# A change to a kernel

A Trainium2 kernel in Tile. Each change is traced through the code before it is run; then its result is given, and at the end why.

## The inputs

From the reference program:

~~~python
kernel_name = 'mk_seq_preln_d1_jaxref_r4_762ed8'
~~~

The reference program's inputs, by name, type and shape:

~~~text
L0_attn_x: float32 [8, 512, 256]
L0_attn_fWin: float32 [256, 1160]
L0_attn_fconvw: float32 [4, 1, 640]
L0_attn_fconvb: float32 [640]
L0_attn_fdtb: float32 [8]
L0_attn_fAlog: float32 [8]
L0_attn_fD: float32 [8]
L0_attn_fnormw: float32 [512]
L0_attn_fWout: float32 [512, 256]
L0_attn_bWin: float32 [256, 1160]
L0_attn_bconvw: float32 [4, 1, 640]
L0_attn_bconvb: float32 [640]
L0_attn_bdtb: float32 [8]
L0_attn_bAlog: float32 [8]
L0_attn_bD: float32 [8]
L0_attn_bnormw: float32 [512]
L0_attn_bWout: float32 [512, 256]
L0_attn_Wo: float32 [512, 256]
L0_attn_bo: float32 [256]
L0_ffn_W: float32 [256, 256]
L0_ffn_b: float32 [256]
L0_ffn_V_r: float32 [256, 32]
L0_ffn_C: float32 [256, 32]
~~~

## The kernel

This version passes the check below. Parts that the changes do not touch are left out, as marked.

~~~python
from contextlib import ExitStack
import concourse.bass as bass
import concourse.tile as tile
from concourse import mybir
from concourse.masks import make_identity
from concourse._compat import with_exitstack
F32 = mybir.dt.float32
AF = mybir.ActivationFunctionType
ALU = mybir.AluOpType
PSUM = bass.MemoryType.PSUM
DRAM = bass.MemoryType.DRAM
P = 128
NB, L, DM = 8, 512, 256
NC = L // P
DI = 512
NS = 64
NH, HD = 8, 64
NK = DM // P
NBLK = DI // P
DPROJ = 2 * DI + 2 * NS + NH
XBC0, DT0 = DI, 2 * DI + 2 * NS
NSG = 2
R = 32
EPS = 1e-5
# ... lines 25 to 42 left out
):
# ... lines 44 to 46 left out
    def pin():
        for i in traced[pinned["upto"]:]:
            if i.engine in pinned:
                tc.add_manual_dep(
                    i, pinned[i.engine].name,
                    mybir.DependencyInfo(mybir.DependencyClass.NoSync, mybir.DependencyReason.DATA),
                    reason="order",
                )
            pinned[i.engine] = i
        pinned["upto"] = len(traced)
    pe, dve, act, pool, sp = nc.tensor, nc.vector, nc.scalar, nc.gpsimd, nc.sync
    const = ctx.enter_context(tc.tile_pool(name="const", bufs=1))
    dram = ctx.enter_context(tc.tile_pool(name="dram", bufs=2, space=DRAM))
    p_seed = ctx.enter_context(tc.tile_pool(name="p_seed", bufs=1, space=PSUM))
    p_proj = ctx.enter_context(tc.tile_pool(name="p_proj", bufs=3, space=PSUM))
    p_tr = ctx.enter_context(tc.tile_pool(name="p_tr", bufs=2, space=PSUM))
    p_y = ctx.enter_context(tc.tile_pool(name="p_y", bufs=2, space=PSUM))
    xin = ctx.enter_context(tc.tile_pool(name="xin", bufs=2))
    seqp = ctx.enter_context(tc.tile_pool(name="seq", bufs=2))
    small = ctx.enter_context(tc.tile_pool(name="small", bufs=2))
    convp = ctx.enter_context(tc.tile_pool(name="conv", bufs=2))
    chp = ctx.enter_context(tc.tile_pool(name="chunk", bufs=2))
    outp = ctx.enter_context(tc.tile_pool(name="outp", bufs=2))
    def ps(p, shape, name):
        return p.tile(shape, F32, name=name, tag=p.name)
    xt = {}
    def load(b, chunks=1):
        xt[b] = xin.tile([P, NC, DM], F32, name=f"x_{b}", tag="x")
        for c in range(0, NC, NC // chunks):
            cs = slice(c, c + NC // chunks)
            sp.dma_start(out=xt[b][:, cs], in_=x[b].rearrange("(c p) d -> p c d", p=P)[:, cs])
    win_sb = const.tile([P, 2, NK, DT0], F32, name="win_sb")
    wdt = const.tile([P, NK, 2, 56], F32, name="wdt")
    conv_sb = const.tile([P, 2, NBLK + 1, 5], F32, name="conv_sb")
    normw_sb = const.tile([P, 2, NBLK], F32, name="normw_sb")
    bo_sb = const.tile([P, DM], F32, name="bo_sb")
    bf_sb = const.tile([P, DM], F32, name="bf_sb")
    dcol = const.tile([P, 2, NBLK], F32, name="dcol")
    dtb_col = const.tile([P, 1], F32, name="dtb_col")
    a_col = const.tile([P, 1], F32, name="a_col")
    def load_win(d, cols):
        sp.dma_start(out=win_sb[:, d, :, cols], in_=win[d].rearrange("(k p) n -> p k n", p=P)[:, :, cols])
    load(0, NC)
    for d in range(2):
        act.dma_start(out=conv_sb[:, d], in_=conv[d].rearrange("(k p) j -> p k j", p=P))
    load_win(0, slice(XBC0, DT0))
    load(1)
    load_win(1, slice(XBC0, DT0))
    pool.memset(wdt, 0.0)
    for d in range(2):
# ... lines 97 to 100 left out
        rows = slice(d * 64, (d + 1) * 64)
# ... lines 102 to 105 left out
    wd2 = const.tile([P, NK, 32], F32, name="wd2")
# ... lines 107 to 115 left out
        for two in range(2):
# ... lines 117 to 120 left out
    ident = const.tile([P, P], F32, name="ident")
    make_identity(nc, ident)
    seed = p_seed.tile([P, NC * P], F32, name="seed")
    zeros = const.tile([P, 1], F32, name="zeros")
    pool.memset(zeros, 0.0)
    neghalf = const.tile([P, NC], F32, name="neghalf")
    pool.memset(neghalf, -0.5)
    eps_col = const.tile([P, 1], F32, name="eps_col")
    pool.memset(eps_col, EPS / P)
    upto = const.tile([P, P + 1], F32, name="upto")
    pool.memset(upto, 1.0)
    onward = const.tile([P, P + 1], F32, name="onward")
    pool.memset(onward, 1.0)
    samed = const.tile([P, P], F32, name="samed")
# ... lines 135 to 137 left out
    fold = const.tile([P, 64], F32, name="fold")
    pool.tensor_tensor(fold, ident[:, :64], ident[:, 64:], ALU.add)
    wy = const.tile([P, 2, NBLK, DM], F32, name="wy")
    wf = const.tile([P, NK, DM], F32, name="wf")
    staged = {}
    def load_weights():
        for d in range(2):
            wot = chp.tile([P, NK, DI], F32, name=f"wot{d}", tag="lam", bufs=6)
            sp.dma_start(out=wot, in_=wout_t[d].rearrange("(k p) n -> p k n", p=P))
            wo_sb = chp.tile([P, NK, DM], F32, name=f"wo_sb{d}", tag="yg", bufs=12)
            sp.dma_start(out=wo_sb, in_=wo[d * DM:(d + 1) * DM].rearrange("(k p) n -> p k n", p=P))
            staged[d] = wot, wo_sb
        wt_sb = chp.tile([P, NK, DM], F32, name="wt_sb", tag="yg", bufs=12)
        sp.dma_start(out=wt_sb, in_=w_t.rearrange("(k p) n -> p k n", p=P))
        vt_sb = outp.tile([R, DM], F32, name="vt_sb", tag="xh2")
        sp.dma_start(out=vt_sb, in_=v_t)
        ct_sb = outp.tile([R, DM], F32, name="ct_sb", tag="xh2")
# ... lines 155 to 157 left out
        sp.dma_start(out=bf_sb, in_=b_ffn.to_broadcast([P, DM]))
    def prepare_wy(d, blks, aside=False):
        wot, wo_sb = staged[d]
        pw = ps(p_y, [P, 2, DM], f"pwy_{d}_{blks[0]}")
        for j, blk in enumerate(blks):
            for k in range(NK):
                pe.matmul(
                    pw[:, j, :], lhsT=wot[:, k, blk * P:(blk + 1) * P], rhs=wo_sb[:, k, :],
                    start=(k == 0), stop=(k == NK - 1),
                )
        for j, blk in enumerate(blks):
            to, scale = wy[:, d, blk, :], normw_sb[:, d, blk:blk + 1]
            if aside:
                act.activation(to, pw[:, j, :], AF.Copy, scale=scale)
            else:
                dve.tensor_scalar(to, pw[:, j, :], scale, None, ALU.mult)
    def prepare_wf():
        wt_sb, vt_sb, ct_sb = staged["ffn"]
        for k in range(NK):
            pw = ps(p_y, [P, DM], f"pwf_{k}")
            pe.matmul(pw, lhsT=vt_sb[:, k * P:(k + 1) * P], rhs=ct_sb, start=True, stop=True)
            dve.tensor_tensor(wf[:, k, :], pw, wt_sb[:, k, :], ALU.add)
    def statistics(src, n, name, only=None, mv=None):
        if mv is None:
            mv = small.tile([P, n, 2], F32, name=f"{name}_mv", tag=f"mv{n}")
        for c in range(n) if only is None else only:
            st = small.tile([P, 6], F32, name=f"{name}_st{c}", tag="st", bufs=4)
            dve.bn_stats(st, src[:, c, :])
            dve.bn_aggr(mv[:, c, :], st)
        return mv
    def inverse(mv, n, name):
        rs = small.tile([P, n], F32, name=f"{name}_rs", tag=f"lnrs{n}")
        pool.tensor_scalar(rs, mv[:, :, 1], 1.0, EPS, ALU.mult, ALU.add)
        pool.tensor_tensor(rs, rs, neghalf[:, :n], ALU.pow)
        return rs
    def scales(mv, n, name):
        rs = inverse(mv, n, name)
        nm = small.tile([P, n], F32, name=f"{name}_nm", tag=f"lnnm{n}")
        pool.tensor_tensor(nm, mv[:, :, 0], rs, ALU.mult)
        pool.tensor_scalar(nm, nm, -1.0, None, ALU.mult)
        return rs, nm
    seq = {b: {} for b in range(NB)}
    def stats1(b, c0):
        seq[b]["mv"] = statistics(xt[b], NC, f"ln1_{b}", range(c0, c0 + 2), seq[b].get("mv"))
    def scales1(b):
        seq[b]["rsnm"] = scales(seq[b].pop("mv"), NC, f"ln1_{b}")
    def norm1(b):
        rs, nm = seq[b].pop("rsnm")
        for c in range(NC):
            act.activation(
                xt[b][:, c, :], xt[b][:, c, :], AF.Identity, bias=nm[:, c:c + 1], scale=rs[:, c:c + 1]
            )
    def turn1(b, k):
        if k == 0:
            seq[b]["xhT"] = seqp.tile([P, NK, L], F32, name=f"xhT_{b}", tag="xhT", bufs=3)
        pt = ps(p_tr, [P, L], f"pxh_{b}_{k}")
        for c in range(NC):
            pe.transpose(pt[:, c * P:(c + 1) * P], xt[b][:, c, k * P:(k + 1) * P], ident)
        act.copy(seq[b]["xhT"][:, k, :], pt)
        if k == NK - 1:
            xt.pop(b)
    def sm(name, b0, shape=(P, P), bufs=1):
        return small.tile(list(shape), F32, name=f"{name}_{b0}", tag=name, bufs=bufs)
    F, W = slice(0, 64), slice(64, P)
    def softplus_v(b0, of):
        v, e = sm("v", b0) if b0 == 0 else of, sm("e", b0)
        act.activation(v, of, AF.Identity, bias=dtb_col[:, 0:1])
        act.activation(e, v, AF.Abs)
        act.activation(e, e, AF.Exp, scale=-1.0)
        return v, e
    def steps_raw(b0):
        half = L // 2
# ... lines 230 to 238 left out
        raw = convp.tile([P, half], F32, name=f"raw_{b0}", tag="raw", bufs=1)
        act.copy(raw, pd)
        rows = sm("v", b0)
        for d in range(2):
            for n, (i, j) in enumerate(quarters):
                for c in range(NC // 2):
                    r, o = d * 64 + ((j * (NC // 2) + c) * NSG + i) * NH, 32 * n + d * NH
                    sp.dma_start(out=rows[r:r + NH, :], in_=raw[o:o + NH, c * P:(c + 1) * P])
        return rows
    def steps_direct(pd, b0, i):
        for c in range(NC // 2):
            o = 24 - (c * NSG + i) * NH
            for k in range(NK):
                for n in range(4):
                    d, j = divmod(n, 2)
                    at = (j * (NC // 2) + c) * P
                    pe.matmul(
                        pd[32 * n:32 * (n + 1), :], lhsT=wdt[:, k, d, o:o + 32],
                        rhs=seq[b0 + i]["xhT"][:, k, at:at + P],
                        start=(i == 0 and c == 0 and k == 0), stop=(i == NSG - 1 and c == NC // 2 - 1 and k == NK - 1),
                        skip_group_check=True, tile_position=(0, 32 * n),
                    )
    class Steps:
        def __init__(self, b0, v, e):
            self.b0, self.v, self.e = b0, v, e
            self.r, self.dt = (sm(k, b0) for k in ("r", "dt"))
        def ratio(m):
            pzu = ps(p_proj if m.b0 else p_tr, [P, 2, P], f"pzu_{m.b0}")
            m.z, m.u = pzu[:, 0, :], pzu[:, 1, :]
            dve.tensor_scalar(m.z, m.e, 2.0, None, ALU.add)
            dve.reciprocal(m.r, m.z)
            dve.tensor_tensor(m.e, m.e, m.r, ALU.mult)
            dve.tensor_tensor(m.u, m.e, m.e, ALU.mult)
        def series(m):
            pol, u = m.r, m.u
            dve.tensor_scalar(pol, u, 1.0 / (2 * LOG1P_TERMS - 1), None, ALU.mult)
            for j in range(LOG1P_TERMS - 2, 0, -1):
                dve.scalar_tensor_tensor(pol, pol, 1.0 / (2 * j + 1), u, ALU.add, ALU.mult)
            dve.scalar_tensor_tensor(m.z, pol, 1.0, m.e, ALU.add, ALU.mult)
            dve.tensor_scalar(m.dt, m.v, 0.0, None, ALU.max)
            dve.scalar_tensor_tensor(m.dt, m.z, 2.0, m.dt, ALU.mult, ALU.add)
            dve.tensor_scalar(m.r, m.dt, a_col[:, 0:1], -1e30, ALU.mult, ALU.max)
        def exponential(m):
            m.da = m.v
            act.activation(m.da, m.r, AF.Exp)
        def decays(m):
            da = m.da
            dve.tensor_tensor_scan(upto[:, 1:], da, zeros.to_broadcast([P, P]), 1.0, ALU.mult, ALU.add)
            dve.tensor_tensor_scan(onward[:, P - 1::-1], da[:, ::-1], zeros.to_broadcast([P, P]), 1.0, ALU.mult, ALU.add)
            dve.memset(da[F, 0:1], 0.0)
            dve.memset(da[W, P - 1:P], 0.0)
            g = {}
            g["dat"] = dram.tile([P, P], F32, name=f"dat_{m.b0}", tag="dat")
            g["dec"] = dram.tile([P, P], F32, name=f"dec_{m.b0}", tag="dec")
# ... lines 293 to 297 left out
        def weigh(m):
            wl = m.e
            pool.tensor_tensor(wl[F], onward[F, 1:], m.dt[F], ALU.mult)
            pool.tensor_tensor(wl[W], upto[W, :P], m.dt[W], ALU.mult)
            seq[m.b0]["g"]["rows"] = m.dt, wl
    def steps_last(b0):
        g = seq[b0]["g"]
        last = g["last"] = sm("last", b0, (P, 64))
        act.activation(last[F], fold[F], AF.Copy, scale=upto[F, P:])
        act.activation(last[W], fold[W], AF.Copy, scale=onward[W, 0:1])
    def steps_by_token(b0):
        g = seq[b0]["g"]
        dt, wl = g.pop("rows")
        pt = ps(p_tr, [P, 2, P], f"pdw_{b0}")
        pe.transpose(pt[:, 0, :], dt, ident)
        pe.transpose(pt[:, 1, :], wl, ident)
        g["dw"] = sm("dw", b0, (P, 2, P), bufs=2)
        act.copy(g["dw"], pt)
    def steps_total(b0):
        g = seq[b0]["g"]
        pt = ps(p_tr, [P, NC, NSG * NH], f"ptot_{b0}")
        pe.matmul(pt.rearrange("p c j -> p (c j)"), lhsT=samed, rhs=g.pop("last"), start=True, stop=True)
        g["tot"] = sm("tot", b0, (P, NC, NSG * NH), bufs=2)
        act.copy(g["tot"][F], pt[F])
        act.copy(g["tot"][W], pt[W, ::-1, :])
    class Block:
        def __init__(self, b, d, blk):
            self.b, self.d, self.blk, self.s = b, d, blk, seq[b]
        def project(self, pool_of=None):
            b, d, blk, s = self.b, self.d, self.blk, self.s
            if ("xc", d) not in s and blk < NBLK:
                s["xc", d] = seqp.tile([P, NBLK, L], F32, name=f"xc_{b}_{d}", tag="xc", bufs=4)
            c0 = XBC0 + blk * P
            pp = self.pp = ps(pool_of or p_proj, [P, L], f"pp_{b}_{d}_{blk}")
            for k in range(NK):
                pe.matmul(
                    pp, lhsT=win_sb[:, d, k, c0:c0 + P], rhs=s["xhT"][:, k, :],
                    start=(k == 0), stop=(k == NK - 1),
                )
            if blk == NBLK:
                self.acc = convp.tile([P, L], F32, name=f"acc_{b}_{d}", tag="acc")
            else:
                self.acc = s["xc", d][:, blk, :]
            self.w = conv_sb[:, d, blk, :]
        def tap(self):
            act.activation(self.acc, self.pp, AF.Identity, bias=self.w[:, 4:5], scale=self.w[:, 3:4])
        def convolve(self):
            for j in range(1, 4):
                to, of = slice(j, L), slice(0, L - j)
                if self.d:
                    to, of = of, to
                dve.scalar_tensor_tensor(
                    self.acc[:, to], self.pp[:, of], self.w[:, 3 - j:4 - j], self.acc[:, to],
                    ALU.mult, ALU.add,
                )
        def convolve_aside(self):
            for j in range(1, 4):
                to, of = slice(j, L), slice(0, L - j)
                if self.d:
                    to, of = of, to
                tmp = chp.tile([P, L], F32, name=f"tmp_{self.b}_{self.d}_{self.blk}_{j}", tag="yg", bufs=12)
                act.activation(tmp[:, to], self.pp[:, of], AF.Copy, scale=self.w[:, 3 - j:4 - j])
                pool.tensor_tensor(self.acc[:, to], self.acc[:, to], tmp[:, to], ALU.add)
        def silu(self):
            b, d, s = self.b, self.d, self.s
            if self.blk < NBLK:
                act.activation(self.acc, self.acc, AF.Silu)
                return
            if "bb" not in s:
                s["bb"] = seqp.tile([P, NC, P], F32, name=f"bb_{b}", tag="bb")
                s["cc"] = seqp.tile([P, NC, P], F32, name=f"cc_{b}", tag="cc")
            bs, cs = slice(0, NS), slice(NS, P)
            for to, rows in ((s["bb"], bs), (s["cc"], cs)):
                half = to[d * NS:(d + 1) * NS]
                act.activation(
                    half if d == 0 else half[:, ::-1, :],
                    self.acc[rows, :].rearrange("p (c t) -> p c t", c=NC), AF.Silu,
                )
    def tokenwise_b(b, pool_of=None):
        s = seq[b]
        pt = ps(pool_of or p_tr, [P, NC, P], f"pbn_{b}")
        for c in range(NC - 1):
            pe.transpose(pt[:, c, :], s["bb"][:, c, :], ident)
        s["bn"] = seqp.tile([P, NC - 1, P], F32, name=f"bn_{b}", tag="bn")
        act.copy(s["bn"], pt[:, :NC - 1, :])
    def hb(ap):
        return ap.rearrange("p (h e) -> p h e", h=NH)
    class Gates:
        def __init__(self, b, c2):
            self.s, self.name, self.pz = seq[b], f"{b}_{c2}", {}
            self.c0 = (2 * c2, NC - 2 - 2 * c2)
            self.s["gates", c2] = self
            self.sz = chp.tile([P, 2, NBLK, 2, P], F32, name=f"sz_{self.name}", tag="sz")
        def of(self, d, second):
            return self.sz[:, d, :, second, :]
        def project(self, d, half):
            cols = slice(self.c0[d] * P, (self.c0[d] + 2) * P)
            pz = self.pz[d, half] = ps(p_proj, [P, 2, 2 * P], f"pz_{self.name}_{d}_{half}")
            for j in range(2):
                blk = 2 * half + j
                for k in range(NK):
                    pe.matmul(
                        pz[:, j, :], lhsT=win_sb[:, d, k, blk * P:(blk + 1) * P],
                        rhs=self.s["xhT"][:, k, cols], start=(k == 0), stop=(k == NK - 1),
                    )
        def silu(self, d, half):
            pz = self.pz.pop((d, half))
            to = self.sz[:, d, 2 * half:2 * half + 2]
            act.activation(
                to if d == 0 else to[:, :, ::-1, :], pz.rearrange("p b (c t) -> p b c t", c=2), AF.Silu
            )
        def project_one(self, d, second):
            n = self.c0[d] + (second if d == 0 else 1 - second)
            pz = self.pz[d, second] = ps(p_proj, [P, NBLK, P], f"pz_{self.name}_{d}_{second}")
            for blk in range(NBLK):
                for k in range(NK):
                    pe.matmul(
                        pz[:, blk, :], lhsT=win_sb[:, d, k, blk * P:(blk + 1) * P],
                        rhs=self.s["xhT"][:, k, n * P:(n + 1) * P], start=(k == 0), stop=(k == NK - 1),
                    )
        def silu_one(self, d, second):
            act.activation(self.of(d, second), self.pz.pop((d, second)), AF.Silu)
    class Pair:
        def __init__(self, b, c):
            self.b, self.c, self.s = b, c, seq[b]
            self.cn = (c, NC - 1 - c)
            self.tcol = [slice(n * P, (n + 1) * P) for n in self.cn]
            self.name = f"{b}_{c}"
            self.r0 = [d * 64 + (n * NSG + self.s["i"]) * NH for d, n in enumerate(self.cn)]
            self.xdt, self.xw = {}, {}
        def tile(self, tag, shape, bufs=2, d=""):
            return chp.tile(list(shape), F32, name=f"{tag}_{self.name}_{d}", tag=tag, bufs=bufs)
        def fetch(m):
            m.lam = [m.tile("lam", (P, NH, P), 6, d) for d in range(2)]
            for d in range(2):
                sp.dma_start(out=m.lam[d].rearrange("p h t -> p (h t)"), in_=m.spread("dat", d, P))
        def fetch_dec(m):
            if m.c:
                m.dec = m.tile("dec", (P, NH, P))
                for d in range(2):
                    sp.dma_start(
                        out=m.dec[d * NS:(d + 1) * NS].rearrange("p h t -> p (h t)"),
                        in_=m.spread("dec", d, NS),
                    )
        def spread(m, key, d, rows):
            of = m.s["g"][key][m.r0[d]:m.r0[d] + NH, :]
            return of.rearrange("h t -> (h t)").unsqueeze(0).to_broadcast([rows, NH * P])
        def scale_c(m):
            if m.c:
                pool.tensor_tensor(
                    m.dec, m.dec, m.s["cc"][:, m.c, :].unsqueeze(1).to_broadcast([P, NH, P]), ALU.mult
                )
        def scan(m, d):
            for a in range(2):
                lam = m.lam[d].rearrange("p (a h) t -> p a (h t)", a=2)[:, a, :]
                sd = seed
                if d:
                    lam, sd = lam[:, ::-1], seed[:, ::-1]
                dve.tensor_tensor_scan(lam, lam, sd, 0.0, ALU.mult, ALU.add)
        def silu_x(m, d):
            x = m.s["xc", d][:, :, m.tcol[d]]
            act.activation(x, x, AF.Silu)
        def turn(m, d, pool_of=None):
            pt = ps(pool_of or p_tr, [P, DI], f"pxs_{m.name}_{d}")
            for blk in range(NBLK):
                pe.transpose(pt[:, blk * P:(blk + 1) * P], m.s["xc", d][:, blk, m.tcol[d]], ident)
            m.xw[d] = m.tile("xs", (P, DI), 4, d)
            act.copy(m.xw[d], pt)
        def scale_x(m, d):
            dw = m.s["g"]["dw"]
            cols = slice(m.r0[d], m.r0[d] + NH)
            m.xdt[d] = m.tile("xdt", (P, DI), 4, d)
            for j, to in ((0, m.xdt[d]), (1, m.xw[d])):
                if j == 0 or m.c < NC - 1:
                    pool.tensor_tensor(
                        hb(to), hb(m.xw[d]), dw[:, j, cols].unsqueeze(2).to_broadcast([P, NH, HD]), ALU.mult
                    )
        def cb(m):
            m.pcb = [ps(p_tr, [P, P], f"cb_{m.name}_{d}") for d in range(2)]
            for d in range(2):
                for u in range(2):
                    rows, us = slice(d * NS, (d + 1) * NS), slice(u * 64, (u + 1) * 64)
                    pe.matmul(
                        m.pcb[d][us, :], lhsT=m.s["bb"][rows, m.c, us], rhs=m.s["cc"][rows, m.c, :],
                        start=True, stop=True,
                    )
        def mix(m, d):
            dve.tensor_tensor(
                m.lam[d], m.lam[d], m.pcb[d].unsqueeze(1).to_broadcast([P, NH, P]), ALU.mult
            )
        def skip(m, d):
            yg = m.s["yg", d, m.cn[d]] = m.tile("yg", (P, NBLK, P), 12, d)
            for blk in range(NBLK):
                act.activation(
                    yg[:, blk, :], m.s["xc", d][:, blk, m.tcol[d]], AF.Copy, scale=dcol[:, d, blk:blk + 1]
                )
        def decay_state(m):
            if 0 < m.c < NC - 1:
                tot = m.s["g"]["tot"][:, m.c, m.s["i"] * NH:(m.s["i"] + 1) * NH]
                m.h_new = m.tile("h", (P, DI))
                pool.tensor_tensor(
                    hb(m.h_new), hb(m.s["h"]), tot.unsqueeze(2).to_broadcast([P, NH, HD]), ALU.mult
                )
        def outputs(m):
            m.py = [ps(p_y, [P, NBLK, P], f"py_{m.name}_{d}") for d in range(2)]
            def add(d, h, lhsT, rhs, first, last):
                blk, two = divmod(h, 2)
                pe.matmul(
                    m.py[d][two * HD:(two + 1) * HD, blk, :], lhsT=lhsT, rhs=rhs, start=first, stop=last,
                    skip_group_check=True,
                )
            order = [(d, 2 * blk + two) for blk in range(NBLK) for d in range(2) for two in range(2)]
            if m.c:
                for d, h in order:
                    rows = slice(d * NS, (d + 1) * NS)
                    add(d, h, m.s["h"][rows, h * HD:(h + 1) * HD], m.dec[rows, h, :], h < 2, False)
            for d in range(2):
                for h in range(NH):
                    add(d, h, m.xdt[d][:, h * HD:(h + 1) * HD], m.lam[d][:, h, :], m.c == 0 and h < 2, h >= NH - 2)
        def add_state(m):
            if m.c == NC - 1:
                return
            pst = m.pst = ps(p_proj, [P, DI], f"pst_{m.name}")
            for d in range(2):
                rows = slice(d * NS, (d + 1) * NS)
                pe.matmul(pst[rows, :], lhsT=m.s["bn"][:, m.c, rows], rhs=m.xw[d], start=True, stop=True)
        def new_state(m):
            if m.c == NC - 1:
                return
            if m.c == 0:
                m.h_new = m.tile("h", (P, DI))
                act.copy(m.h_new, m.pst)
            else:
                dve.tensor_tensor(m.h_new, m.h_new, m.pst, ALU.add)
            m.s["h"] = m.h_new
        def evict(m, d):
            yg = m.s["yg", d, m.cn[d]]
            dve.tensor_tensor(yg, m.py[d], yg, ALU.add)
        def gates(m, d):
            return m.s["gates", m.c // 2].of(d, m.c % 2)
        def times_gate(m, d):
            yg = m.s["yg", d, m.cn[d]]
            pool.tensor_tensor(yg, yg, m.gates(d), ALU.mult)
        def square(m, d):
            act.activation(m.gates(d), m.s["yg", d, m.cn[d]], AF.Square)
        def norm_sum(m):
            m.ss = ps(p_tr, [P, 2, P], f"ss_{m.name}")
            for d in range(2):
                pe.transpose(m.ss[:, d, :], m.gates(d)[:, 0, :], ident)
        def norm_mean(m):
            m.rs = small.tile([P, 2], F32, name=f"rms_{m.name}", tag="rms", bufs=8)
            for d in range(2):
                act.activation(
                    m.ss[:, d, :], m.ss[:, d, :], AF.Identity, bias=eps_col[:, 0:1], scale=1.0 / DI,
                    accum_out=m.rs[:, d:d + 1],
                )
        def norm_power(m):
            pool.tensor_tensor(m.rs, m.rs, neghalf[:, :2], ALU.pow)
            for d in range(2):
                m.s["rs", d, m.cn[d]] = m.rs[:, d:d + 1]
        def presum(m):
            sq = m.s["gates", m.c // 2].sz[:, :, :, m.c % 2, :]
            pool.tensor_tensor(sq[:, :, :2], sq[:, :, :2], sq[:, :, 2:], ALU.add)
            pool.tensor_tensor(sq[:, :, 0], sq[:, :, 0], sq[:, :, 1], ALU.add)
    class Tail:
        def __init__(self, b, c):
            self.b, self.c, self.s, self.name = b, c, seq[b], f"{b}_{c}"
            self.last = (b, c) == (NB - 1, NC - 1)
            self.adds = dve if begin[ends.index((b, c))] in range(n - NC, n) else pool
            self.rows = slice(c * P, (c + 1) * P)
        def load(t):
            t.x1 = outp.tile([P, 1, DM], F32, name=f"x1_{t.name}", tag="x1", bufs=4)
            sp.dma_start(out=t.x1[:, 0, :], in_=x[t.b, t.rows, :])
        def bias1(t):
            t.adds.tensor_tensor(t.x1[:, 0, :], t.x1[:, 0, :], bo_sb, ALU.add)
        def project(t):
            if t.last:
                t.pm = [ps(p_proj, [P, DM], f"pm_{t.name}_{d}") for d in range(2)]
            else:
                at = begin[ends.index((t.b, t.c))]
                pm = ps(p_proj if at >= n - NC and (t.b, t.c) != (NB - 1, 2) else p_y, [P, 2, DM], f"pm_{t.name}")
                t.pm = [pm[:, d, :] for d in range(2)]
            for d in range(2):
                yg = t.s.pop(("yg", d, t.c))
                for blk in range(NBLK):
                    pe.matmul(
                        t.pm[d], lhsT=yg[:, blk, :], rhs=wy[:, d, blk, :],
                        start=(blk == 0), stop=(blk == NBLK - 1),
                    )
        def residual(t):
            for d in range(2):
                dve.scalar_tensor_tensor(
                    t.x1[:, 0, :], t.pm[d], t.s["rs", d, t.c], t.x1[:, 0, :], ALU.mult, ALU.add
                )
            t.mv = statistics(t.x1, 1, f"ln2_{t.name}")
        def scales(t):
            t.rs, t.nm = scales(t.mv, 1, f"ln2_{t.name}")
        def norm2(t):
            t.xh = outp.tile([P, DM], F32, name=f"xh2_{t.name}", tag="xh2")
            act.activation(t.xh, t.x1[:, 0, :], AF.Identity, bias=t.nm, scale=t.rs)
        def norm2_v(t):
            rs = inverse(t.mv, 1, f"ln2_{t.name}")
            t.xh = outp.tile([P, DM], F32, name=f"xh2_{t.name}", tag="xh2")
            dve.tensor_scalar(t.xh, t.x1[:, 0, :], t.mv[:, 0, 0:1], rs, ALU.subtract, ALU.mult)
        def bias2(t):
            t.adds.tensor_tensor(t.x1[:, 0, :], t.x1[:, 0, :], bf_sb, ALU.add)
        def turn(t):
            pt = ps(p_tr, [P, NK, P], f"pxt_{t.name}")
            for k in range(NK):
                pe.transpose(pt[:, k, :], t.xh[:, k * P:(k + 1) * P], ident)
            t.xT = outp.tile([P, NK, P], F32, name=f"xT_{t.name}", tag="xT")
            act.copy(t.xT, pt)
        def ffn(t):
            t.pf = ps(p_proj if t.b == NB - 1 and t.c in (0, 3) else p_y, [P, DM], f"pf_{t.name}")
            for k in range(NK):
                pe.matmul(t.pf, lhsT=t.xT[:, k, :], rhs=wf[:, k, :], start=(k == 0), stop=(k == NK - 1))
        def add_ffn(t):
            dve.tensor_tensor(t.x1[:, 0, :], t.pf, t.x1[:, 0, :], ALU.add)
        def store(t):
            sp.dma_start(out=out[t.b, t.rows, :], in_=t.x1[:, 0, :])
    blocks = [(d, blk) for blk in [NBLK, *range(NBLK)] for d in range(2)]
    first = {key: Block(0, *key) for key in blocks}
    load_weights()
    xh = xt[0]
    halves = []
    for c0 in range(0, NC, 2):
        mv = statistics(xh[:, c0:c0 + 2], 2, f"ln1_0_{c0}")
        halves.append((mv, inverse(mv, 2, f"ln1_0_{c0}")))
    for half, (mv, rs) in enumerate(halves):
        for j in range(2):
            c = 2 * half + j
            dve.tensor_scalar(xh[:, c, :], xh[:, c, :], mv[:, j, 0:1], rs[:, j:j + 1], ALU.subtract, ALU.mult)
    seq[0]["xhT"] = seqp.tile([P, NK, L], F32, name="xhT_0", tag="xhT", bufs=3)
    pt = [ps(p_tr, [P, L], f"pxh_0_{k}") for k in range(NK)]
    for c in range(NC):
        for k in range(NK):
            pe.transpose(pt[k][:, c * P:(c + 1) * P], xh[:, c, k * P:(k + 1) * P], ident)
    act.copy(seq[0]["xhT"][:, 0, :], pt[0])
    dve.tensor_copy(seq[0]["xhT"][:, 1, :], pt[1])
    xt.pop(0)
    load(2)
    def projected(*key):
        first[key].project(p_y if key[1] in (2, 3) else None)
    def tap(*key):
        first[key].tap()
    def conv(*key):
        first[key].convolve()
    for j in range(NC):
        act.copy(seed[:, j * P:(j + 1) * P], ident)
# ... lines 647 to 649 left out
    scales1(1)
    projected(0, NBLK)
    tap(0, NBLK)
    projected(0, 0)
    conv(0, NBLK)
    tap(0, 0)
    projected(0, 1)
    norm1(1)
    pdt = ps(p_y, [P, P], "pdt_0")
    steps_direct(pdt, 0, 0)
    tap(0, 1)
    projected(0, 2)
    for k in range(NK):
# ... lines 663 to 681 left out
    st.weigh()
    order = [(b, c) for b in range(NB) for c in range(NC)]
    n = len(order)
    pairs = {i: Pair(*order[i]) for i in range(2)}
    for i in range(2):
        pairs[i].fetch()
        pairs[i].fetch_dec()
    q = pairs[0]
    projected(1, 1)
    tap(1, 1)
    conv(1, NBLK)
    first[1, 1].convolve_aside()
    projected(1, 2)
    tap(1, 2)
    conv(1, 0)
    projected(1, 3)
    tap(1, 3)
    first[1, 3].convolve_aside()
    q.silu_x(0)
    first[0, NBLK].silu()
    gates = Gates(0, 0)
    gates.project_one(0, 0)
    gates.project_one(1, 0)
    steps_by_token(0)
    q.turn(0)
    conv(1, 2)
    q.scale_x(0)
    first[1, NBLK].silu()
    q.silu_x(1)
    ahead = Block(1, *blocks[0])
    ahead.project()
    prepare_wy(0, (0, 1), True)
    q.turn(1, p_y)
    q.cb()
    q.scan(0)
    q.scan(1)
    gates.silu_one(0, 0)
    q.scale_x(1)
    prepare_wy(0, (2, 3), True)
    tokenwise_b(0, p_y)
    pairs[1].silu_x(0)
    gates.silu_one(1, 0)
    pairs[1].silu_x(1)
    q.skip(0)
# ... lines 726 to 729 left out
    todo = {}
    for b in range(1, NB):
        if b == 1:
            share = ((0, 0, 4), (0, 1, 3), (0, 2, 3))
        else:
            share = ((b - 2, 3, 3), (b - 1, 0, 3), (b - 1, 1, 1), (b - 1, 2, 3))
        k = 0
# ... lines 737 to 743 left out
    def when(t, *what):
        for one in t if isinstance(t, list) else [t]:
            if one is not None:
                for w in what:
                    if w:
                        getattr(one, w)()
    def begun(at):
        return [tails[j] for j in range(n) if begin[j] == at]
    def gated(i):
        ones = []
        if i < NC - 1:
            b, c = order[i + 1]
            g = seq[b]["gates", c // 2] if c % 2 else Gates(b, c // 2)
            ones += [(g.project_one, g.silu_one, d, c % 2) for d in range(2)]
        d = i % 2
        b, c = order[min(i + 2 - d, n - 1)]
        if NC - 2 <= i < n - 2:
            g = seq[b]["gates", c // 2] if d else Gates(b, c // 2)
            ones += [(g.project, g.silu, d, half) for half in range(2)]
        return ones
    st = raw = late = before = None
    for i in range(n):
# ... lines 766 to 768 left out
        gates = None
        def gate(j):
            nonlocal gates
            if gates is None:
                gates = gated(i)
            if j < len(gates):
                gates[j][0](*gates[j][2:])
        def gate_silu(j):
            if j < len(gates):
                gates[j][1](*gates[j][2:])
        work = todo.get((b, c), [])
        work = work + [None] * (4 - len(work))
        even = b % NSG == 0
        ahead = b + 2 if even else b + 1
        if i + 2 < n:
            if not (st and not even and c == 2):
                pairs[i + 2] = Pair(*order[i + 2])
                pairs[i + 2].fetch()
        if (c == 0 if even else c == 1) and b + 3 < NB:
            load(b + 3)
        when(t0, "scales")
        hold = q is not None and c == NC - 1
        if work[0] is None or hold:
            when(t0, "norm2")
        if b:
            p.decay_state()
            if q:
                q.scale_c()
        p.outputs()
        early = q is not None and b == NB - 1
        if early:
            q.scan(0)
        for d in range(2):
            p.evict(d)
            p.times_gate(d)
        p.add_state()
        p.new_state()
        if q:
            q.turn(0)
            if not hold:
                q.turn(1)
        if hold:
            when(before, "norm_sum", "norm_mean")
            when(late, "silu")
        elif work[0] is not None:
            when(t0, "norm2")
        when(work[0], "project" if i else None, "tap")
        if hold:
            if work[0] is None:
                gate(0)
            q.turn(1)
        if not q:
            when(t[:1], "bias1", "project")
        when(t0, "turn")
        if not hold:
            when(before, "norm_sum", "norm_mean")
        for d in range(2):
            p.square(d)
        if even and c in (1, 3) and ahead < NB:
            norm1(ahead + (c == 3))
        if not hold:
            when(late, "silu")
        if st and not even and c == 2:
            st.exponential()
        if q:
            if not hold or work[0] is not None:
                gate(0)
            q.cb()
            gate_silu(0)
            if i == 0:
                steps_last(0)
            for d in range(2):
                q.scale_x(d)
        when(t0, "bias2")
        if q:
            if not early:
                q.scan(0)
            q.scan(1)
            q.skip(0)
        when(work[0], "convolve", "silu")
        if i == 0:
            prepare_wy(1, (0, 1))
        if q:
            q.mix(0)
            q.mix(1)
        if st and not even and c == 2:
            st.decays()
            steps_last(ahead)
            pairs[i + 2] = Pair(*order[i + 2])
            pairs[i + 2].fetch()
        when(t0, "ffn", "add_ffn")
        when(t if q else t[1:], "bias1")
        when(before, "norm_power")
        if q and not b:
            q.scale_c()
        p.presum()
        if st and not even and c == 2:
            st.weigh()
        for one in t:
            if q or one is not t[0]:
                when(one, "project")
            when(one, "residual")
        if even and 1 <= c <= 2 and ahead + 1 < NB:
            stats1(ahead + 1, 2 * c - 2)
        if even and c == 0 and ahead < NB:
            stats1(ahead, 2)
            if b == 0:
                stats1(ahead, 0)
            scales1(ahead)
        if not even and c == 3 and b + 3 < NB:
            stats1(b + 3, 0)
        if even and c == 2 and ahead + 1 < NB:
            scales1(ahead + 1)
        when(work[1], "project", "tap")
        if i == 0:
            prepare_wy(1, (2, 3))
        elif i == 1:
            prepare_wf()
        when(work[1], "convolve")
        if not even and c == 3 and ahead < NB:
            steps_total(ahead)
        if raw is not None and c == 1:
            st = Steps(b + 1, *softplus_v(b + 1, raw))
            raw = None
# ... lines 893 to 898 left out
        if i == 0:
            steps_total(0)
        if even and c in (1, 3) and ahead < NB:
            turn1(ahead + (c == 3), 0)
            turn1(ahead + (c == 3), 1)
        if b == 0:
            when(work[2:], "project", "tap")
# ... lines 906 to 923 left out
        late, before = work[2:] if i else work[1:], p
# ... lines 925 to 952 left out
def kernel(**inputs):
# ... lines 954 to 957 left out
    def both(name):
        return [g[f"L0_attn_f{name}"], g[f"L0_attn_b{name}"]]
# ... lines 960 to 977 left out
    args = [
        nc.dram_tensor(k, v.shape, mybir.dt.from_np(v.dtype), kind="ExternalInput").ap()
        for k, v in arrays.items()
    ]
    args.append(nc.dram_tensor("out_0_dram", (NB, L, DM), F32, kind="ExternalOutput").ap())
# ... lines 983 to 987 left out
~~~

## The check

Each version is built for the chip and then run in the instruction-level simulator with its race detector on. The run must end, and the outputs must be finite and agree with the reference within bounds. A version can fail by a data race, a semaphore race, a deadlock, NaN or inf, wrong values, a read of memory that it has not written, or a refusal by the build. The simulator fills memory that was never written with NaN and refuses most reads of bytes that still belong to an earlier tile. Tile gives a tile its slot at its first write; tiles of one tag take their slots in the order in which the code first writes them, while other ready work may be reordered; a deadlock over slots is found when the kernel is built.

## Change 1, to the kernel above

~~~diff
--- before.py
+++ after.py
@@ -58,7 +58,7 @@
     const = ctx.enter_context(tc.tile_pool(name="const", bufs=1))
     dram = ctx.enter_context(tc.tile_pool(name="dram", bufs=2, space=DRAM))
     p_seed = ctx.enter_context(tc.tile_pool(name="p_seed", bufs=1, space=PSUM))
-    p_proj = ctx.enter_context(tc.tile_pool(name="p_proj", bufs=3, space=PSUM))
+    p_work = [ctx.enter_context(tc.tile_pool(name=f"p_work{k}", bufs=1, space=PSUM)) for k in range(3)]
     p_tr = ctx.enter_context(tc.tile_pool(name="p_tr", bufs=2, space=PSUM))
     p_y = ctx.enter_context(tc.tile_pool(name="p_y", bufs=2, space=PSUM))
     xin = ctx.enter_context(tc.tile_pool(name="xin", bufs=2))
@@ -69,6 +69,12 @@
     outp = ctx.enter_context(tc.tile_pool(name="outp", bufs=2))
     def ps(p, shape, name):
         return p.tile(shape, F32, name=name, tag=p.name)
+    clock, free = [0.0], [0.0] * 3
+    def ps_work(shape, name, long, held):
+        k = min(range(3), key=lambda j: free[j])
+        clock[0] = max(clock[0], free[k]) + long
+        free[k] = clock[0] + held
+        return ps(p_work[k], shape, name)
     xt = {}
     def load(b, chunks=1):
         xt[b] = xin.tile([P, NC, DM], F32, name=f"x_{b}", tag="x")
@@ -263,7 +269,7 @@
             self.b0, self.v, self.e = b0, v, e
             self.r, self.dt = (sm(k, b0) for k in ("r", "dt"))
         def ratio(m):
-            pzu = ps(p_proj if m.b0 else p_tr, [P, 2, P], f"pzu_{m.b0}")
+            pzu = ps_work([P, 2, P], f"pzu_{m.b0}", 0.0, 7.0) if m.b0 else ps(p_tr, [P, 2, P], "pzu_0")
             m.z, m.u = pzu[:, 0, :], pzu[:, 1, :]
             dve.tensor_scalar(m.z, m.e, 2.0, None, ALU.add)
             dve.reciprocal(m.r, m.z)
@@ -323,12 +329,14 @@
     class Block:
         def __init__(self, b, d, blk):
             self.b, self.d, self.blk, self.s = b, d, blk, seq[b]
-        def project(self, pool_of=None):
+        def project(self, pool_of=None, held=4.0):
             b, d, blk, s = self.b, self.d, self.blk, self.s
             if ("xc", d) not in s and blk < NBLK:
                 s["xc", d] = seqp.tile([P, NBLK, L], F32, name=f"xc_{b}_{d}", tag="xc", bufs=4)
             c0 = XBC0 + blk * P
-            pp = self.pp = ps(pool_of or p_proj, [P, L], f"pp_{b}_{d}_{blk}")
+            pp = self.pp = ps(pool_of, [P, L], f"pp_{b}_{d}_{blk}") if pool_of else ps_work(
+                [P, L], f"pp_{b}_{d}_{blk}", 1.8, held
+            )
             for k in range(NK):
                 pe.matmul(
                     pp, lhsT=win_sb[:, d, k, c0:c0 + P], rhs=s["xhT"][:, k, :],
@@ -392,7 +400,7 @@
             return self.sz[:, d, :, second, :]
         def project(self, d, half):
             cols = slice(self.c0[d] * P, (self.c0[d] + 2) * P)
-            pz = self.pz[d, half] = ps(p_proj, [P, 2, 2 * P], f"pz_{self.name}_{d}_{half}")
+            pz = self.pz[d, half] = ps_work([P, 2, 2 * P], f"pz_{self.name}_{d}_{half}", 1.8, 1.3)
             for j in range(2):
                 blk = 2 * half + j
                 for k in range(NK):
@@ -408,7 +416,7 @@
             )
         def project_one(self, d, second):
             n = self.c0[d] + (second if d == 0 else 1 - second)
-            pz = self.pz[d, second] = ps(p_proj, [P, NBLK, P], f"pz_{self.name}_{d}_{second}")
+            pz = self.pz[d, second] = ps_work([P, NBLK, P], f"pz_{self.name}_{d}_{second}", 1.8, 1.3)
             for blk in range(NBLK):
                 for k in range(NK):
                     pe.matmul(
@@ -458,7 +466,7 @@
             x = m.s["xc", d][:, :, m.tcol[d]]
             act.activation(x, x, AF.Silu)
         def turn(m, d, pool_of=None):
-            pt = ps(pool_of or p_tr, [P, DI], f"pxs_{m.name}_{d}")
+            pt = ps(pool_of, [P, DI], f"pxs_{m.name}_{d}") if pool_of else ps_work([P, DI], f"pxs_{m.name}_{d}", 0.5, 0.8)
             for blk in range(NBLK):
                 pe.transpose(pt[:, blk * P:(blk + 1) * P], m.s["xc", d][:, blk, m.tcol[d]], ident)
             m.xw[d] = m.tile("xs", (P, DI), 4, d)
@@ -498,26 +506,30 @@
                 pool.tensor_tensor(
                     hb(m.h_new), hb(m.s["h"]), tot.unsqueeze(2).to_broadcast([P, NH, HD]), ALU.mult
                 )
-        def outputs(m):
+        def add(m, d, h, lhsT, rhs, first, last):
+            blk, two = divmod(h, 2)
+            pe.matmul(
+                m.py[d][two * HD:(two + 1) * HD, blk, :], lhsT=lhsT, rhs=rhs, start=first, stop=last,
+                skip_group_check=True,
+            )
+        def outputs_of_state(m):
             m.py = [ps(p_y, [P, NBLK, P], f"py_{m.name}_{d}") for d in range(2)]
-            def add(d, h, lhsT, rhs, first, last):
-                blk, two = divmod(h, 2)
-                pe.matmul(
-                    m.py[d][two * HD:(two + 1) * HD, blk, :], lhsT=lhsT, rhs=rhs, start=first, stop=last,
-                    skip_group_check=True,
-                )
-            order = [(d, 2 * blk + two) for blk in range(NBLK) for d in range(2) for two in range(2)]
             if m.c:
-                for d, h in order:
-                    rows = slice(d * NS, (d + 1) * NS)
-                    add(d, h, m.s["h"][rows, h * HD:(h + 1) * HD], m.dec[rows, h, :], h < 2, False)
-            for d in range(2):
-                for h in range(NH):
-                    add(d, h, m.xdt[d][:, h * HD:(h + 1) * HD], m.lam[d][:, h, :], m.c == 0 and h < 2, h >= NH - 2)
+                for blk in range(NBLK):
+                    for d in range(2):
+                        for h in (2 * blk, 2 * blk + 1):
+                            rows = slice(d * NS, (d + 1) * NS)
+                            m.add(d, h, m.s["h"][rows, h * HD:(h + 1) * HD], m.dec[rows, h, :], h < 2, False)
+        def outputs_within(m, d):
+            clock[0] += 1.5
+            for h in range(NH):
+                m.add(
+                    d, h, m.xdt[d][:, h * HD:(h + 1) * HD], m.lam[d][:, h, :], m.c == 0 and h < 2, h >= NH - 2
+                )
         def add_state(m):
             if m.c == NC - 1:
                 return
-            pst = m.pst = ps(p_proj, [P, DI], f"pst_{m.name}")
+            pst = m.pst = ps_work([P, DI], f"pst_{m.name}", 1.0, 1.2)
             for d in range(2):
                 rows = slice(d * NS, (d + 1) * NS)
                 pe.matmul(pst[rows, :], lhsT=m.s["bn"][:, m.c, rows], rhs=m.xw[d], start=True, stop=True)
@@ -541,7 +553,7 @@
         def square(m, d):
             act.activation(m.gates(d), m.s["yg", d, m.cn[d]], AF.Square)
         def norm_sum(m):
-            m.ss = ps(p_tr, [P, 2, P], f"ss_{m.name}")
+            m.ss = ps_work([P, 2, P], f"ss_{m.name}", 0.3, 1.3)
             for d in range(2):
                 pe.transpose(m.ss[:, d, :], m.gates(d)[:, 0, :], ident)
         def norm_mean(m):
@@ -572,10 +584,11 @@
             t.adds.tensor_tensor(t.x1[:, 0, :], t.x1[:, 0, :], bo_sb, ALU.add)
         def project(t):
             if t.last:
-                t.pm = [ps(p_proj, [P, DM], f"pm_{t.name}_{d}") for d in range(2)]
+                t.pm = [ps_work([P, DM], f"pm_{t.name}_{d}", 1.8, 2.0) for d in range(2)]
             else:
                 at = begin[ends.index((t.b, t.c))]
-                pm = ps(p_proj if at >= n - NC and (t.b, t.c) != (NB - 1, 2) else p_y, [P, 2, DM], f"pm_{t.name}")
+                mine = at >= n - NC and (t.b, t.c) != (NB - 1, 2)
+                pm = ps_work([P, 2, DM], f"pm_{t.name}", 3.5, 2.0) if mine else ps(p_y, [P, 2, DM], f"pm_{t.name}")
                 t.pm = [pm[:, d, :] for d in range(2)]
             for d in range(2):
                 yg = t.s.pop(("yg", d, t.c))
@@ -602,13 +615,14 @@
         def bias2(t):
             t.adds.tensor_tensor(t.x1[:, 0, :], t.x1[:, 0, :], bf_sb, ALU.add)
         def turn(t):
-            pt = ps(p_tr, [P, NK, P], f"pxt_{t.name}")
+            pt = ps_work([P, NK, P], f"pxt_{t.name}", 0.3, 1.0)
             for k in range(NK):
                 pe.transpose(pt[:, k, :], t.xh[:, k * P:(k + 1) * P], ident)
             t.xT = outp.tile([P, NK, P], F32, name=f"xT_{t.name}", tag="xT")
             act.copy(t.xT, pt)
         def ffn(t):
-            t.pf = ps(p_proj if t.b == NB - 1 and t.c in (0, 3) else p_y, [P, DM], f"pf_{t.name}")
+            mine = t.b == NB - 1 and t.c in (0, 3)
+            t.pf = ps_work([P, DM], f"pf_{t.name}", 1.0, 1.0) if mine else ps(p_y, [P, DM], f"pf_{t.name}")
             for k in range(NK):
                 pe.matmul(t.pf, lhsT=t.xT[:, k, :], rhs=wf[:, k, :], start=(k == 0), stop=(k == NK - 1))
         def add_ffn(t):
@@ -637,7 +651,7 @@
     xt.pop(0)
     load(2)
     def projected(*key):
-        first[key].project(p_y if key[1] in (2, 3) else None)
+        first[key].project(p_y if key[1] in (2, 3) else None, 20.0)
     def tap(*key):
         first[key].tap()
     def conv(*key):
@@ -703,7 +717,7 @@
     gates.project_one(0, 0)
     gates.project_one(1, 0)
     steps_by_token(0)
-    q.turn(0)
+    q.turn(0, p_tr)
     conv(1, 2)
     q.scale_x(0)
     first[1, NBLK].silu()
@@ -794,15 +808,21 @@
             p.decay_state()
             if q:
                 q.scale_c()
-        p.outputs()
+        p.outputs_of_state()
+        if q and i:
+            q.cb()
+        p.add_state()
+        for d in range(2):
+            p.outputs_within(d)
+        if q and not i:
+            q.cb()
         early = q is not None and b == NB - 1
         if early:
             q.scan(0)
+        p.new_state()
         for d in range(2):
             p.evict(d)
             p.times_gate(d)
-        p.add_state()
-        p.new_state()
         if q:
             q.turn(0)
             if not hold:
@@ -812,7 +832,9 @@
             when(late, "silu")
         elif work[0] is not None:
             when(t0, "norm2")
-        when(work[0], "project" if i else None, "tap")
+        if work[0] and i:
+            work[0].project(held=6.0)
+        when(work[0], "tap")
         if hold:
             if work[0] is None:
                 gate(0)
@@ -833,7 +855,6 @@
         if q:
             if not hold or work[0] is not None:
                 gate(0)
-            q.cb()
             gate_silu(0)
             if i == 0:
                 steps_last(0)
@@ -879,7 +900,9 @@
             stats1(b + 3, 0)
         if even and c == 2 and ahead + 1 < NB:
             scales1(ahead + 1)
-        when(work[1], "project", "tap")
+        if work[1]:
+            work[1].project(held=3.0)
+        when(work[1], "tap")
         if i == 0:
             prepare_wy(1, (2, 3))
         elif i == 1:
~~~

### Trace

1. The hunks in the diff's order:
 - `p_proj` (3 buffers under one tag) becomes `p_work0..2`, three pools with `bufs=1`.
 - New `ps_work` picks pool `k` by the smallest `free[k]` at trace time and updates `clock` and `free`.
 - `ratio`: `pzu` for `b0 != 0` moves to `ps_work(0.0, 7.0)`.
 - `Block.project`: work tile with (1.8, held), held defaulting to 4.0.
 - `Gates.project` and `project_one`: (1.8, 1.3).
 - `Pair.turn`: moves from `p_tr` to `ps_work(0.5, 0.8)` unless a pool is given.
 - `outputs` splits into `outputs_of_state` and `outputs_within`, the latter adding 1.5 to the clock.
 - `add_state`, `norm_sum`, `Tail.project`, `Tail.turn`, `ffn`: work tiles, some formerly in `p_tr`.
 - `projected` passes held 20.0. The prologue's `q.turn(0)` names `p_tr`.
 - Main loop: `q.cb()` and `p.add_state()` move earlier, and `new_state` precedes the evicts.
 - `work[0]` and `work[1]` project with held 6.0 and 3.0.

2. PSUM space. `seed` is 512 fp32, which is 2 KiB or one bank. Before: 1+3+2+2 = 8 banks. After: 1+1+1+1+2+2 = 8. The Trainium skill's PSUM page gives 8 banks of 2 KiB per partition. The largest work tile is `[P, 2, 2 * P]`, 2048 bytes. The space fits.

3. Names. Every printed use of `p_proj` is replaced. `ps_work` closes over `clock`, `free` and `p_work`, mutates lists only, and needs no `nonlocal`. `Block.project(held=6.0)` matches its signature. `m.add` is now a method and gets `d, h, lhsT, rhs, first, last` in that order.

4. Accumulation flags. Is `start` still met first in each bank half? With `m.c` nonzero, `outputs_of_state` goes through blk 0..3, d 0..1 and two heads, exactly the old `order`. `h < 2` starts each 64-partition half, and `outputs_within` then has `start` false. With `m.c == 0`, `outputs_within` starts at h = 0 and 1, which write different partition halves. The inserted `add_state` and `cb` write other pools' banks. This closes on `m.c == 0 and h < 2`.

5. The early `q.cb()`. It reads `s["bb"]` and `s["cc"]` of q's sequence. Blocks are ordered NBLK first, so their `silu` belongs to the early shares. For b = 1 the ahead block and its partner fall in the first shares, while q first reaches sequence 1 at i = 3. `q.cb()` fills both `p_tr` slots until `q.mix`. The printed users between them, `q.turn`, `norm_sum` and `Tail.turn`, have all moved to `ps_work`. `turn1` and `steps_total` come after `mix`. No `p_tr` cycle shows.

6. State and operands. `outputs_of_state` reads `m.s["h"]` before `new_state` replaces it, and `decay_state` writes a separate `h_new`. `add_state` reads `bn` and `xw[d]`, both made earlier. Engines and memories of all operands are as before.

7. The chooser by hand, in the prologue. Start: clock 0, free [0, 0, 0].
 - (0,NBLK): k=0, clock 1.8, free0 21.8.
 - (0,0): k=1, clock 3.6, free1 23.6.
 - (0,1): k=2, clock 5.4, free2 25.4.
 - (0,2) takes `p_y`, as will (0,3), (1,2) and (1,3).
 - (1,NBLK) and (1,0) fall in lines left out between, since `conv(1, NBLK)` and `conv(1, 0)` follow in print. In that order: k=0, clock 23.6, free0 43.6; then k=1, clock 25.4, free1 45.4.
 - (1,1): k=2, clock 27.2, free2 47.2.

8. Next, `gates.project_one(0, 0)`: k=0, clock 45.4, free0 = 46.7. Its former tile (1,NBLK) was last read by the printed `conv(1, NBLK)`, earlier in the text. `gates.project_one(1, 0)`: k=1, clock 47.2, free1 = 48.5. The former (1,0) tile was read by `conv(1, 0)`, also earlier. `q.turn(0, p_tr)` takes no work slot.

9. Then `ahead.project()` sees free [46.7, 48.5, 47.2] and picks k=0. Slot 0 holds `pz_0_0_0_0`, whose only reader is `gates.silu_one(0, 0)`. That reader is written after `ahead.project()`, `prepare_wy(0, (0, 1), True)`, `q.turn(1, p_y)`, `q.cb()` and the scans. With the old three-buffer tag, the slot left by (1,1) was available here, because `first[1, 1].convolve_aside()` precedes. That slot is now k=2 with 47.2, and it loses to 46.7.

10. Is that a cycle or only a stall? In program order per engine:
 - PE: `ahead.project` matmuls, then `prepare_wy` matmuls, then `turn` transposes.
 - ACT: `prepare_wy`'s `act.activation(to, pw[:, j, :], AF.Copy, ...)`, then `act.copy(m.xw[d], pt)`, then `silu_one(0, 0)`.

 The first `ahead` matmul needs slot 0 released by `silu_one(0, 0)`. ACT reaches that only after the `prepare_wy` copies, which need PE matmuls standing behind `ahead`. Under program order this is a closed loop.

11. Is program order enforced? `pin()` runs over `traced[pinned["upto"]:]` and adds an edge from each instruction to the previous one on its engine, reason "order". Its calls and the initial `upto` are in lines left out. If it covers the prologue, the loop of step 10 is fixed at build. If the prologue is unpinned, the scheduler may run `prepare_wy`'s matmuls first and escape.

12. The first loop trip, i=0, from clock 49.0 and free [53.0, 48.5, 47.2].
 - `add_state`: k=2, clock 50.0, free2 51.2. Two `outputs_within` bring the clock to 53.0.
 - `q.turn(0)`: k=1, clock 53.5, free1 54.3.
 - `q.turn(1)`: k=2, clock 54.0, free2 54.8.
 - `gate(0)`: k=0, free0 53.0, still held by the `ahead` block until its later `convolve`.

 DVE reaches that `convolve` after `q.scan(0)` and `q.scan(1)`, which need only `lam` and `seed`. Its `tap` is earlier on ACT. This is a stall without a cycle. A middle trip has the same kind of exposure: `work[0].project(held=6.0)` may be outlived by its tile, with DVE scans in between. In the last trip `q` is None and tails use `ps_work` with immediate readers.

13. Weighing. Values, flags, space and names hold. The fault in sight is the prologue's slot choice: the `ahead` tile queues behind a gate tile whose reader follows dependent PE and ACT work. A deadlock found at build is the likeliest result, conditional on `pin` covering the prologue. If it does not, the kernel would probably pass. The riskiest access is then that same `ahead` write, ordered by the slot release after `silu_one(0, 0)`.

Verdict before the run: it deadlocks (chance of passing: 36 in 100).

### Result

The version deadlocked.

~~~text
DeadlockException: Deadlock detected!
Tile pp_1_0_4_470 (needed by I-471, InstMatmult from kernel.py::341) is waiting for a slot of tag 'p_work0' of pool 'p_work0' (bufs=1); all of that tag's slots are held by pz_0_0_0_0_431.
Tile lam_0_2_0_530 (needed by I-532, InstDMACopy from kernel.py::441) is waiting for a slot of tag 'lam' of pool 'chunk' (bufs=6); all of that tag's slots are held by lam_0_0_0_378, lam_0_0_1_379, lam_0_1_0_382, lam_0_1_1_383, wot0_159, wot1_163.
If the tiles on a line above must be live at the same time, raise bufs= for their tag or give some of them another tag.
  line 1006, in kernel: with tile.TileContext(nc) as tc:
~~~

## Trying a fix

Steps 9 and 10 found it: `pp_1_0_4_470` (I-471) is the `ahead` tile, refused `p_work0` while `pz_0_0_0_0_431` awaits `silu_one(0, 0)`. The `lam_0_2_0_530` line is downstream: `wot0_159` awaits `prepare_wy`. The reader has to precede the slot's next writer.

~~~diff
--- before.py
+++ after.py
@@ -724,4 +724,5 @@
     q.silu_x(1)
     ahead = Block(1, *blocks[0])
+    gates.silu_one(0, 0)
     ahead.project()
     prepare_wy(0, (0, 1), True)
@@ -730,5 +731,4 @@
     q.scan(0)
     q.scan(1)
-    gates.silu_one(0, 0)
     q.scale_x(1)
     prepare_wy(0, (2, 3), True)
~~~

The moved activation needs only the matmuls of `project_one(0, 0)`, which stand earlier, so slot 0 is released without any PE work behind `ahead.project()`. The chooser's numbers stay as traced. In trip 0 `gate(0)` still waits for the `ahead` block's `convolve`, which needs only the earlier tap and the scans. The remaining risk is a second slot loop through left-out gate, `work[2:]` or `ratio` lines. Chance of passing: 62 in 100.

The patched version passed the check.

The run shows that with `silu_one(0, 0)` before `ahead.project()` the build finds no deadlock and the checks pass. It was not made on a chip, and it does not show whether `gate(0)` stalls in trip 0. The forecast's "needs only the earlier tap and the scans" is false: the evictions also precede that `convolve` on DVE. The patch cures the fault for the check and keeps the change. It gives up `ahead` starting before that activation; giving `ahead` bank k=2 is another place.

## Why change 1 failed

The deciding rule comes from the message and the code: a `bufs=1` slot is released only when every use of its tile is done, whatever `free` estimates. So no use of the old tile may stand, through any engine's order, behind work that needs the slot's next tile. Before the change one tag had three slots, and the one left by `(1, 1)`, whose reader `convolve_aside` was already written, could serve `ahead`. That each engine is kept in order, likely by `pin()`, rests on left-out lines.

On a chip. The build stops while the instructions are being ordered, so no program exists and nothing reaches a chip.

The trace in hindsight. Steps 9 and 10 decided it, and both hold. Step 12 is false in "tails use `ps_work` with immediate readers": with `q` None, `when(t[:1], "bias1", "project")` runs well before `residual`, with `norm_sum` taking a work tile in between. Step 7's order of `(1, NBLK)` and `(1, 0)`, and step 11's condition on `pin`, rested on left-out lines. The message confirms the resulting slot and that the build could not escape. If the left-out lines between `ahead.project()` and `gate(0)` take no work tile, step 12's numbers for i=0 apply unchanged to the patched version: `gate(0)` takes k=0, the bank of `ahead`, at 53.0, and that run passed, so the reuse there closes no loop.

To carry over. When one multi-buffer PSUM tag is split into `bufs=1` pools picked by estimated times, replay the chooser through the prologue and the loop. For each reused bank, check that no use of the old tile stands, on its engine, behind work that waits, through any chain, for the new tile's first write or for anything ordered after that write.
